# PE filler matmuls into the spare half of the x-product PSUM bank, with one group of gate matmuls issued earlier

A Trainium2 kernel in raw Bass, reviewed for correctness before it was run.

## The reference

~~~python
import numpy as np
import jax
import jax.numpy as jnp
def _softmax(x, axis=-1):
    return jax.nn.softmax(x, axis=axis)
def _gelu(x):
    return jax.nn.gelu(x, approximate=True)
def _silu(x):
    return jax.nn.silu(x)
def _sigmoid(x):
    return jax.nn.sigmoid(x)
def _layernorm(x, axis=-1, eps=1e-05):
    m = jnp.mean(x, axis=axis, keepdims=True)
    v = jnp.var(x, axis=axis, keepdims=True)
    return (x - m) / jnp.sqrt(v + eps)
def _scatter_add(tgt, idx, src, axis=0):
    return tgt.at[idx].add(src)
def _segment_sum(src, seg, n):
    return jax.ops.segment_sum(src, seg, n)
kernel_name = 'mk_cond_resid_d1_seqx_r4_6d75ab'
def setup_inputs(seed: int=0):
    np.random.seed(seed)
    _w = jnp.asarray
    def _rec_inputs():
        import jax
        import jax.numpy as jnp
        _rk = jax.random.key(seed)
        x = -0.000125 + 0.9999 * jax.random.normal(jax.random.fold_in(_rk, 1), (4, 512, 256), jnp.float32)
        _lenS = 512 - jax.random.randint(jax.random.fold_in(_rk, 7), (4,), 0, max(1, 512 // 4) + 1, jnp.int32)
        _lenS2 = 512 - jax.random.randint(jax.random.fold_in(_rk, 8), (4,), 0, max(1, 512 // 4) + 1, jnp.int32)
        cond_1024 = -0.00493535 + 1.00056 * jax.random.normal(jax.random.fold_in(_rk, 11), (4, 256), jnp.float32)
        return (x, cond_1024)
    x, cond_1024 = _rec_inputs()
    def _L0_cond_setup():
        import jax, jax.numpy as jnp
        import numpy as np
        D = 256
        H = 256
        N = 64
        T = 128
        def _lstm(x, h0, Wx, Wh, b):
            xW = jnp.einsum('ntd,dk->tnk', x, Wx) + b
            c0 = jnp.zeros_like(h0)
            Hdim = h0.shape[1]
            def step(carry, xw_t):
                prev_h, prev_c = carry
                a = xw_t + prev_h @ Wh
                i = jax.nn.sigmoid(a[:, 0:Hdim])
                f = jax.nn.sigmoid(a[:, Hdim:2 * Hdim])
                o = jax.nn.sigmoid(a[:, 2 * Hdim:3 * Hdim])
                g = jnp.tanh(a[:, 3 * Hdim:4 * Hdim])
                next_c = f * prev_c + i * g
                next_h = o * jnp.tanh(next_c)
                return ((next_h, next_c), next_h)
            _, hs = jax.lax.scan(step, (h0, c0), xW)
            return jnp.transpose(hs, (1, 0, 2))
        key = jax.random.key(seed)
        k1, k2, k3, k4 = jax.random.split(key, 4)
        x = jax.random.normal(k1, (N, T, D), dtype=jnp.float32)
        h0 = jax.random.normal(k2, (N, H), dtype=jnp.float32)
        Wx = jax.random.normal(k3, (D, 4 * H), dtype=jnp.float32) / np.sqrt(D)
        Wh = jax.random.normal(k4, (H, 4 * H), dtype=jnp.float32) / np.sqrt(H)
        b = jnp.zeros((4 * H,), dtype=jnp.float32)
        return {'x': x, 'h0': h0, 'Wx': Wx, 'Wh': Wh, 'b': b}
    _L0_cond_all = _L0_cond_setup()
    _L0_cond_in = {k: v for k, v in _L0_cond_all.items() if k in ('Wx', 'Wh', 'b')}
    del _L0_cond_all
    return {'x': x, 'cond_1024': cond_1024, 'L0_cond_Wx': _L0_cond_in['Wx'], 'L0_cond_Wh': _L0_cond_in['Wh'], 'L0_cond_b': _L0_cond_in['b']}
def reference(x, cond_1024, L0_cond_Wx, L0_cond_Wh, L0_cond_b):
    import jax
    import jax.numpy as jnp
    def _L0_cond_ref(x, h0, Wx, Wh, b):
        import jax, jax.numpy as jnp
        import numpy as np
        D = 256
        H = 256
        N = 64
        T = 128
        def _lstm(x, h0, Wx, Wh, b):
            xW = jnp.einsum('ntd,dk->tnk', x, Wx) + b
            c0 = jnp.zeros_like(h0)
            Hdim = h0.shape[1]
            def step(carry, xw_t):
                prev_h, prev_c = carry
                a = xw_t + prev_h @ Wh
                i = jax.nn.sigmoid(a[:, 0:Hdim])
                f = jax.nn.sigmoid(a[:, Hdim:2 * Hdim])
                o = jax.nn.sigmoid(a[:, 2 * Hdim:3 * Hdim])
                g = jnp.tanh(a[:, 3 * Hdim:4 * Hdim])
                next_c = f * prev_c + i * g
                next_h = o * jnp.tanh(next_c)
                return ((next_h, next_c), next_h)
            _, hs = jax.lax.scan(step, (h0, c0), xW)
            return jnp.transpose(hs, (1, 0, 2))
        return _lstm(x, h0, Wx, Wh, b)
    x = x + _L0_cond_ref(x, cond_1024, L0_cond_Wx, L0_cond_Wh, L0_cond_b)
    return x
_drawn_inputs = setup_inputs
def setup_inputs(seed=0):
    import zlib
    import numpy as np
    out = dict(_drawn_inputs(seed))
    spreads = {'L0_cond_b': (0.0, 0.1)}
    factors = {}
    for name, (base, spread) in spreads.items():
        noise = np.random.default_rng([zlib.crc32(name.encode()), seed]).standard_normal(out[name].shape)
        drawn = base * np.exp(spread * noise) if base else spread * noise
        out[name] = jnp.asarray(drawn.astype(out[name].dtype))
    for name, factor in factors.items():
        out[name] = (out[name] * factor).astype(out[name].dtype)
    return out
~~~

## The kernel before

This version passed the check below.

~~~python
import concourse.bass as bass
from concourse import mybir
from contextlib import ExitStack
def lstm_residual_kernel(nc: bass.Bass, x: bass.AP, cond: bass.AP, w_x: bass.AP, w_h: bass.AP, bias: bass.AP,
                         out: bass.AP):
    f32 = mybir.dt.float32
    ACT = mybir.ActivationFunctionType
    ALU = mybir.AluOpType
    N, T, D = x.shape
    Q, M, R = 4, 2, 32
    QD = M * R
    STEPS = R // N
    I, F, O, G = range(4)
    NG = w_h.shape[1] // D
    W = M * R
    BA, BB, BF, BO = range(4)
    ROWS = (BA, BB)
    GC = 4 * W
    AB = (BA, BB)
    CHUNKS = T // STEPS
    DMA = 16
    K = 3
    WIN = R + N
    X_PRODUCT_AT = (3, 4)
    X_PART_AT = STEPS - 2
    UNIT_COLUMNS = slice(GC - 4 * R, GC)
    ctx = ExitStack()
    with ctx:
        def sb(name, shape):
            return ctx.enter_context(nc.sbuf_tensor(name, shape, f32))
        def ps(name, shape):
            return ctx.enter_context(nc.psum_tensor(name, shape, f32))
        def sem(name):
            return ctx.enter_context(nc.semaphore(name))
        wx_raw = sb("wx_raw", [128, M, NG * D])
        wh_raw = sb("wh_raw", [128, M, NG * D])
        wx = sb("wx", [128, M, Q, GC])
        wh = sb("wh", [128, M, Q, GC])
        wh_o = sb("wh_o", [128, M, M, Q * R])
        bias_raw = sb("bias_raw", [128, NG, QD])
        bias_rows = sb("bias_rows", [128, GC])
        ident = sb("ident", [128, 128])
        h0_rows = sb("h0_rows", [128, QD])
        table_probe = sb("table_probe", [128, 2])
        h0_units = sb("h0_units", [128, QD])
        x_next = sb("x_next", [128, QD])
        x_units = sb("x_units", [128, QD])
        x_here = sb("x_here", [128, QD])
        x_part = sb("x_part", [128, GC])
        x_part_units = sb("x_part_units", [128, UNIT_COLUMNS.stop - UNIT_COLUMNS.start])
        tanh_f = sb("tanh_f", [128, M, N])
        tanh_o = sb("tanh_o", [128, M, N])
        half_d = sb("half_d", [128, M, N])
        scan_both = sb("scan_both", [128, M, 2 * K * N])
        scan_in = [scan_both[:, m, :] for m in range(M)]
        cell = sb("cell", [128, M, N, K])
        h_pad = sb("h_pad", [128, M, (STEPS + 1) * WIN])
        h_rows = sb("h_rows", [128, QD])
        y_rows = sb("y_rows", [128, QD])
        gates = {k: ps(f"gates{k}", [128, 512]) for k in ROWS}
        f_units = [ps(f"f_units{m}", [128, 512]) for m in range(M)]
        o_units = [ps(f"o_units{m}", [128, 512]) for m in range(M)]
        x_acc = ps("x_acc", [128, 512])
        a_bank = ps("a_bank", [128, 512])
        turned = {BA: a_bank[:, 0:W], BB: sb("turned_b", [128, W])[:]}
        tanh_c = [a_bank[:, W:W + N], sb("tanh_c1", [128, N])[:]]
        wx_loaded = [sem(f"wx_loaded{b}") for b in range(M)]
        wh_loaded = [sem(f"wh_loaded{b}") for b in range(M)]
        bias_loaded = sem("bias_loaded")
        h0_loaded = sem("h0_loaded")
        zeroed = sem("zeroed")
        ident_zeroed = sem("ident_zeroed")
        ident_made = sem("ident_made")
        wx_made = sem("wx_made")
        wh_made = sem("wh_made")
        bias_made = sem("bias_made")
        h0_turned = sem("h0_turned")
        x_next_loaded = sem("x_next_loaded")
        x_turned = sem("x_turned")
        x_here_loaded = sem("x_here_loaded")
        x_acc_done = sem("x_acc_done")
        x_part_made = sem("x_part_made")
        x_part_turned = sem("x_part_turned")
        h_turned_back = sem("h_turned_back")
        y_made = sem("y_made")
        y_stored = sem("y_stored")
        gates_done = {k: sem(f"gates_done{k}") for k in ROWS}
        gates_turned = {k: sem(f"gates_turned{k}") for k in ROWS}
        o_done = [sem(f"o_done{m}") for m in range(M)]
        f_done = [sem(f"f_done{m}") for m in range(M)]
        tanh_f_done = [sem(f"tanh_f_done{m}") for m in range(M)]
        forgotten = [sem(f"forgotten{m}") for m in range(M)]
        tanh_ig_done = [sem(f"tanh_ig_done{m}") for m in range(M)]
        kept_done = sem("kept_done")
        o_tanh_done = sem("o_tanh_done")
        cell_done = [sem(f"cell_done{m}") for m in range(M)]
        tanh_done = [sem(f"tanh_done{m}") for m in range(M)]
        h_done = [sem(f"h_done{m}") for m in range(M)]
        block = ctx.enter_context(nc.Block())
        def columns_of(k):
            return slice(k * W, (k + 1) * W)
        def h_at(m, t):
            at = (t % STEPS + 1) * WIN
            return h_pad[:, m, at:at + N]
        def h_stationary(m, t):
            start = STEPS * WIN if t == 0 else t * R
            return h_pad[:, m, start:start + R]
        def x_quadrant(ap, t0, q):
            return ap[:, bass.ds(t0, STEPS), q * QD:(q + 1) * QD].rearrange("n t c -> t n c")
        @block.sync
        def _(sp):
            def load_weights(raw, w, loaded):
                for b in range(M):
                    for q in range(Q):
                        at = q * QD + b * R
                        sp.dma_start(raw[q * R:(q + 1) * R, b, :], w[at:at + R, :]).then_inc(loaded[b], DMA)
            load_weights(wx_raw, w_x, wx_loaded)
            for q in range(Q):
                sp.dma_start(x_next[q * R:(q + 1) * R, :], x_quadrant(x, 0, q)).then_inc(x_next_loaded, DMA)
            load_weights(wh_raw, w_h, wh_loaded)
            def load_next(chunk):
                sp.wait_ge(x_turned, chunk)
                for q in range(Q):
                    sp.dma_start(x_next[q * R:(q + 1) * R, :],
                                 x_quadrant(x, chunk * STEPS, q)).then_inc(x_next_loaded, DMA)
            def load_here(chunk):
                for q in range(Q):
                    sp.dma_start(x_here[q * R:(q + 1) * R, :],
                                 x_quadrant(x, chunk * STEPS, q)).then_inc(x_here_loaded, DMA)
            def store(chunk):
                sp.wait_ge(y_made, chunk + 1)
                for q in range(Q):
                    sp.dma_start(x_quadrant(out, chunk * STEPS, q),
                                 y_rows[q * R:(q + 1) * R, :]).then_inc(y_stored, DMA)
                sp.wait_ge(y_stored, (chunk + 1) * (Q * DMA))
            load_next(1)
            load_here(0)
            with sp.Fori(0, CHUNKS - 2) as k:
                load_next(k + 2)
                store(k)
                load_here(k + 1)
            store(CHUNKS - 2)
            load_here(CHUNKS - 1)
            store(CHUNKS - 1)
        @block.gpsimd
        def _(pool):
            nc.gpsimd.memset(ident[:], 0.0).then_inc(ident_zeroed, 1)
            pool.wait_ge(ident_zeroed, 1)
            nc.gpsimd.affine_select(out=ident[:], in_=ident[:], compare_op=ALU.not_equal, fill=1.0, base=0,
                                    pattern=[[-1, 128]], channel_multiplier=1).then_inc(ident_made, 1)
        @block.scalar
        def _(act):
            for q in range(Q):
                act.dma_start(bias_raw[q * R:(q + 1) * R, :, :],
                              bias.rearrange("(g q c) -> q g c", g=NG, q=Q)[q:q + 1, :, :].broadcast_to(
                                  [R, NG, QD])).then_inc(bias_loaded, DMA)
            act.wait_ge(zeroed, 1)
            for q in range(Q):
                act.dma_start(h0_rows[q * R:q * R + N, :], cond[:, q * QD:(q + 1) * QD]).then_inc(h0_loaded, DMA)
            nc.scalar.activation(table_probe[:, 1:2], table_probe[:, 0:1], ACT.Tanh)
            act.wait_ge(zeroed, 2)
            def of_step(k, t):
                return turned[k].rearrange("p (g c) -> p g c", g=M)[:, :, t * N:(t + 1) * N]
            with act.Fori(0, T, STEPS) as t0:
                for t in range(STEPS):
                    now = t0 + (t + 1)
                    for m in range(M):
                        act.wait_ge(f_done[m], now)
                        nc.scalar.activation(tanh_f[:, m, :], f_units[m][:, t * N:(t + 1) * N], ACT.Tanh).then_inc(tanh_f_done[m], 1)
                        act.wait_ge(gates_turned[AB[m]], now)
                        gap = K * N - 1
                        at = K - 1
                        ig = scan_in[m][:, at:at + 2 * gap].rearrange("p (g c) -> p g c", g=2)[:, :, 0:K * (N - 1) + 1:K]
                        nc.scalar.activation(ig, of_step(AB[m], t), ACT.Tanh).then_inc(tanh_ig_done[m], 1)
                    for m in range(M):
                        act.wait_ge(o_done[m], now)
                        nc.scalar.activation(tanh_o[:, m, :], o_units[m][:, t * N:(t + 1) * N], ACT.Tanh).then_inc(o_tanh_done, 1)
                        act.wait_ge(cell_done[m], now)
                        nc.scalar.activation(tanh_c[m], cell[:, m, :, K - 1], ACT.Tanh, scale=0.5).then_inc(tanh_done[m], 1)
                    nc.scalar.activation(half_d[:], cell[:, :, :, K - 1], ACT.Copy, scale=0.5).then_inc(kept_done, 1)
        @block.vector
        def _(dve):
            def permute(made, raw, factor):
                nc.vector.tensor_scalar(made[:, :, columns_of(BF)], raw[:, F, :, :], 0.5 * factor, None, ALU.mult)
                pairs = made[:, :, BA * W:(BB + 1) * W].rearrange("p q (m g r) -> p q m g r", m=M, g=2)
                for place, (gate, half) in enumerate(((G, 1.0), (I, 0.5))):
                    nc.vector.tensor_scalar(pairs[:, :, :, place, :], raw[:, gate, :, :].rearrange("p q (m r) -> p q m r", m=M),
                                            half * factor, None, ALU.mult)
                return nc.vector.tensor_scalar(made[:, :, columns_of(BO)], raw[:, O, :, :], 0.5 * factor, None, ALU.mult)
            def make_wh_o(b):
                return nc.vector.tensor_scalar(wh_o[:, b, :, :].rearrange("p m (q r) -> p q m r", q=Q),
                                               wh_raw[:, b, O * D:(O + 1) * D].rearrange("p (q m r) -> p q m r", q=Q, m=M),
                                               0.25, None, ALU.mult)
            def permute_matrix(made, raw, b, factor, loaded):
                dve.wait_ge(loaded[b], Q * DMA)
                return permute(made[:, b, :, :], raw[:, b, :].rearrange("p (g q c) -> p g q c", g=NG, q=Q), factor)
            def make_x_part(chunk):
                dve.wait_ge(x_acc_done, chunk + 1)
                nc.vector.tensor_tensor(x_part[:], x_acc[:, 0:GC], bias_rows[:], ALU.add).then_inc(x_part_made, 1)
            def turn_x_part(chunk):
                dve.wait_ge(x_part_made, chunk + 1)
                nc.vector.transpose(x_part_units[:], x_part[:, UNIT_COLUMNS]).then_inc(x_part_turned, 1)
            nc.vector.memset(table_probe[:], 0.0)
            nc.vector.memset(h0_rows[:], 0.0).then_inc(zeroed, 1)
            nc.vector.memset(half_d[:], 0.0)
            for m in range(M):
                nc.vector.memset(scan_in[m][:, 0:K * N:K], 0.0)
                nc.vector.memset(scan_in[m][:, 1:K * N:K], 1.0)
                nc.vector.memset(scan_in[m][:, K * N:2 * K * N:K], 1.0)
            nc.vector.memset(h_pad[:], 0.0).then_inc(zeroed, 1)
            for b in range(M):
                permute_matrix(wx, wx_raw, b, 1.0, wx_loaded).then_inc(wx_made, 1)
            dve.wait_ge(x_next_loaded, Q * DMA)
            nc.vector.transpose(x_units[:], x_next[:]).then_inc(x_turned, 1)
            dve.wait_ge(bias_loaded, Q * DMA)
            permute(bias_rows[:].rearrange("p (q c) -> p q c", q=1),
                    bias_raw[:].rearrange("p g (q c) -> p g q c", q=1), 1.0).then_inc(bias_made, 1)
            permute_matrix(wh, wh_raw, 0, 0.5, wh_loaded).then_inc(wh_made, 1)
            make_wh_o(0).then_inc(wh_made, 1)
            dve.wait_ge(bias_made, 1)
            make_x_part(0)
            turn_x_part(0)
            permute_matrix(wh, wh_raw, 1, 0.5, wh_loaded).then_inc(wh_made, 1)
            make_wh_o(1).then_inc(wh_made, 1)
            dve.wait_ge(h0_loaded, Q * DMA)
            nc.vector.transpose(h0_units[:], h0_rows[:]).then_inc(h0_turned, 1)
            dve.wait_ge(h0_turned, 1)
            for m in range(M):
                nc.vector.tensor_scalar(h_at(m, -1), h0_units[:, m * R:m * R + N],
                                        2.0, None, ALU.mult).then_inc(h_done[m], 1)
            def turn_back(chunk):
                for m in range(M):
                    dve.wait_ge(h_done[m], chunk * STEPS + (STEPS + 1))
                nc.vector.transpose(h_rows[:], h_pad[:, :, WIN:].rearrange("p m (t c) -> p m t c", c=WIN)[:, :, :, 0:N]
                                    ).then_inc(h_turned_back, 1)
            def residual(chunk):
                dve.wait_ge(h_turned_back, chunk + 1)
                dve.wait_ge(x_here_loaded, (chunk + 1) * (Q * DMA))
                nc.vector.scalar_tensor_tensor(out=y_rows[:], in0=h_rows[:], scalar=0.5, in1=x_here[:],
                                               op0=ALU.mult, op1=ALU.add).then_inc(y_made, 1)
            def step(chunk, t, first, ahead):
                now = chunk * STEPS + (t + 1)
                if not first and t == 0:
                    turn_back(chunk - 1)
                if not first and t == 1:
                    residual(chunk - 1)
                if ahead and t == 2:
                    dve.wait_ge(x_next_loaded, (chunk + 2) * (Q * DMA))
                    nc.vector.transpose(x_units[:], x_next[:]).then_inc(x_turned, 1)
                if ahead and t == X_PART_AT:
                    make_x_part(chunk + 1)
                if ahead and t == X_PART_AT + 1:
                    turn_x_part(chunk + 1)
                def turn(k):
                    dve.wait_ge(gates_done[k], now)
                    nc.vector.transpose(turned[k], gates[k][:, 0:W]).then_inc(gates_turned[k], 1)
                def forget(m):
                    dve.wait_ge(tanh_f_done[m], now)
                    nc.vector.scalar_tensor_tensor(out=scan_in[m][:, K * N + K - 1:2 * K * N:K], in0=tanh_f[:, m, :], scalar=1.0,
                                                   in1=half_d[:, m, :], op0=ALU.add, op1=ALU.mult).then_inc(forgotten[m], 1)
                def update(m):
                    dve.wait_ge(forgotten[m], now)
                    dve.wait_ge(tanh_ig_done[m], now)
                    nc.vector.tensor_tensor_scan(cell[:, m, :, :].rearrange("p n k -> p (n k)"), scan_in[m][:, 0:K * N],
                                                 scan_in[m][:, K * N:2 * K * N], 0.0, ALU.mult,
                                                 ALU.add).then_inc(cell_done[m], 1)
                def hidden(m):
                    dve.wait_ge(tanh_done[m], now)
                    nc.vector.scalar_tensor_tensor(out=h_at(m, t), in0=tanh_o[:, m, :], scalar=1.0,
                                                   in1=tanh_c[m], op0=ALU.add,
                                                   op1=ALU.mult).then_inc(h_done[m], 1)
                turn(BA)
                forget(0)
                turn(BB)
                update(0)
                forget(1)
                update(1)
                hidden(0)
                hidden(1)
            for t in range(STEPS):
                step(0, t, True, True)
            with dve.Fori(1, CHUNKS - 1) as k:
                for t in range(STEPS):
                    step(k, t, False, True)
            for t in range(STEPS):
                step(CHUNKS - 1, t, False, False)
            turn_back(CHUNKS - 1)
            residual(CHUNKS - 1)
        @block.tensor
        def _(pe):
            def x_product(b, chunk):
                if b == 0:
                    pe.wait_ge(x_turned, chunk + 1)
                for q in range(Q):
                    last = nc.tensor.matmul(x_acc[q * R:(q + 1) * R, 0:GC], x_units[:, b * R:(b + 1) * R],
                                            wx[:, b, q, :], start=b == 0, stop=b == M - 1,
                                            tile_position=(0, q * R), skip_group_check=True)
                if b == M - 1:
                    last.then_inc(x_acc_done, 1)
            def inject(k):
                for q in range(Q):
                    nc.tensor.matmul(gates[k][q * R:(q + 1) * R, 0:W], ident[:, q * R:(q + 1) * R],
                                     x_part[:, columns_of(k)], start=True, stop=False,
                                     tile_position=(0, q * R), skip_group_check=True)
            def inject_units(bank, k, m):
                at = k * W + m * R - UNIT_COLUMNS.start
                for q in range(Q):
                    nc.tensor.matmul(bank[q * R:(q + 1) * R, 0:R], ident[:, q * R:(q + 1) * R],
                                     x_part_units[:, at:at + R], start=True, stop=False,
                                     tile_position=(0, q * R), skip_group_check=True)
            def inject_o(m):
                at = BO * W + m * R - UNIT_COLUMNS.start
                for p in range(Q // 2):
                    nc.tensor.matmul(o_units[m][p * 2 * R:(p + 1) * 2 * R, 0:R], ident[:, p * 2 * R:(p + 1) * 2 * R],
                                     x_part_units[:, at:at + R], start=True, stop=False,
                                     tile_position=(0, p * 2 * R), skip_group_check=True)
            def inject_early():
                for k in ROWS:
                    inject(k)
                for m in range(M):
                    inject_units(f_units[m], BF, m)
            def step(chunk, t, ahead):
                now = chunk * STEPS + (t + 1)
                def rows(b, k, columns=slice(0, W)):
                    for q in range(Q):
                        last = nc.tensor.matmul(gates[k][q * R:(q + 1) * R, columns], h_stationary(b, t),
                                                wh[:, b, q, k * W + columns.start:k * W + columns.stop],
                                                start=False, stop=b == M - 1,
                                                tile_position=(0, q * R), skip_group_check=True)
                    return last
                def units(b, bank, k, m):
                    at = k * W + m * R
                    for q in range(Q):
                        last = nc.tensor.matmul(bank[q * R:(q + 1) * R, t * N:(t + 1) * N], wh[:, b, q, at:at + R],
                                                h_at(b, t - 1), start=False, stop=b == M - 1,
                                                tile_position=(0, q * R), skip_group_check=True)
                    return last
                def o_part(b, m):
                    for p in range(Q // 2):
                        last = nc.tensor.matmul(o_units[m][p * 2 * R:(p + 1) * 2 * R, t * N:(t + 1) * N],
                                                wh_o[:, b, m, p * 2 * R:(p + 1) * 2 * R],
                                                h_at(b, t - 1), start=False, stop=b == M - 1,
                                                tile_position=(0, p * 2 * R), skip_group_check=True)
                    return last
                pe.wait_ge(h_done[0], now)
                rows(0, BA)
                units(0, f_units[0], BF, 0)
                pe.wait_ge(h_done[1], now)
                rows(1, BA).then_inc(gates_done[BA], 1)
                units(1, f_units[0], BF, 0).then_inc(f_done[0], 1)
                rows(0, BB)
                rows(1, BB).then_inc(gates_done[BB], 1)
                units(0, f_units[1], BF, 1)
                units(1, f_units[1], BF, 1).then_inc(f_done[1], 1)
                if t == 0:
                    for m in range(M):
                        inject_o(m)
                for m in range(M):
                    o_part(0, m)
                    o_part(1, m).then_inc(o_done[m], 1)
                if ahead and t in X_PRODUCT_AT:
                    x_product(X_PRODUCT_AT.index(t), chunk + 1)
                if ahead and t == STEPS - 1:
                    for k in ROWS:
                        pe.wait_ge(gates_turned[k], now)
                    for m in range(M):
                        pe.wait_ge(tanh_f_done[m], now)
                    pe.wait_ge(x_part_turned, chunk + 2)
                    inject_early()
            pe.wait_ge(wx_made, M)
            for b in range(M):
                x_product(b, 0)
            pe.wait_ge(ident_made, 1)
            pe.wait_ge(zeroed, 2)
            pe.wait_ge(x_part_turned, 1)
            inject_early()
            pe.wait_ge(wh_made, 2 * M)
            with pe.Fori(0, CHUNKS - 1) as k:
                for t in range(STEPS):
                    step(k, t, True)
            for t in range(STEPS):
                step(CHUNKS - 1, t, False)
_INS = ['x', 'cond_1024', 'L0_cond_Wx', 'L0_cond_Wh', 'L0_cond_b']
def kernel(**inputs):
    import numpy as _np
    import concourse.bacc as _bacc
    from concourse import mybir as _mybir
    from concourse.bass_utils import run_bass_kernel_spmd as _run
    nc = _bacc.Bacc("TRN2", target_bir_lowering=False, num_devices=1)
    arrays, args = {}, []
    for name in _INS:
        a = _np.ascontiguousarray(inputs[name])
        arrays[f"in_{name}_dram"] = a
        args.append(nc.dram_tensor(f"in_{name}_dram", a.shape, _mybir.dt.from_np(a.dtype), kind="ExternalInput").ap())
    shape = inputs["x"].shape
    args.append(nc.dram_tensor("out_dram", shape, _mybir.dt.float32, kind="ExternalOutput").ap())
    lstm_residual_kernel(nc, *args)
    r = _run(nc, [arrays], core_ids=[0])
    return r.results[0]["out_dram"]
~~~

## The change

The change keeps TensorE active through the part of each LSTM step where it would wait for the activation and vector chain, so that its clock stays up. It does this with a matmul of a zero stationary tile into the unused columns 256 to 511 of `x_acc`, and holds that filler back at the step where VectorE evacuates the bank. It also starts the first half of the `BB` gate product as soon as `h_done[0]` arrives, so that less work remains after `h_done[1]`.

~~~diff
--- before.py
+++ after.py
@@ -54,8 +54,9 @@
         scan_both = sb("scan_both", [128, M, 2 * K * N])
         scan_in = [scan_both[:, m, :] for m in range(M)]
         cell = sb("cell", [128, M, N, K])
         h_pad = sb("h_pad", [128, M, (STEPS + 1) * WIN])
+        zeros = sb("zeros", [128, R])
         h_rows = sb("h_rows", [128, QD])
         y_rows = sb("y_rows", [128, QD])
         gates = {k: ps(f"gates{k}", [128, 512]) for k in ROWS}
         f_units = [ps(f"f_units{m}", [128, 512]) for m in range(M)]
@@ -202,8 +203,10 @@
                 nc.vector.transpose(x_part_units[:], x_part[:, UNIT_COLUMNS]).then_inc(x_part_turned, 1)
             nc.vector.memset(table_probe[:], 0.0)
             nc.vector.memset(h0_rows[:], 0.0).then_inc(zeroed, 1)
             nc.vector.memset(half_d[:], 0.0)
+            nc.vector.memset(zeros[:], 0.0)
+            nc.vector.memset(x_acc[:], 0.0)
             for m in range(M):
                 nc.vector.memset(scan_in[m][:, 0:K * N:K], 0.0)
                 nc.vector.memset(scan_in[m][:, 1:K * N:K], 1.0)
                 nc.vector.memset(scan_in[m][:, K * N:2 * K * N:K], 1.0)
@@ -318,8 +321,11 @@
                 for k in ROWS:
                     inject(k)
                 for m in range(M):
                     inject_units(f_units[m], BF, m)
+            def keep_busy():
+                nc.tensor.matmul(x_acc[0:R, GC:2 * GC], zeros[:], wh[:, 0, 0, :], start=False, stop=True,
+                                 tile_position=(0, 0), skip_group_check=True)
             def step(chunk, t, ahead):
                 now = chunk * STEPS + (t + 1)
                 def rows(b, k, columns=slice(0, W)):
                     for q in range(Q):
@@ -344,12 +350,12 @@
                     return last
                 pe.wait_ge(h_done[0], now)
                 rows(0, BA)
                 units(0, f_units[0], BF, 0)
+                rows(0, BB)
                 pe.wait_ge(h_done[1], now)
                 rows(1, BA).then_inc(gates_done[BA], 1)
                 units(1, f_units[0], BF, 0).then_inc(f_done[0], 1)
-                rows(0, BB)
                 rows(1, BB).then_inc(gates_done[BB], 1)
                 units(0, f_units[1], BF, 1)
                 units(1, f_units[1], BF, 1).then_inc(f_done[1], 1)
                 if t == 0:
@@ -359,15 +365,22 @@
                     o_part(0, m)
                     o_part(1, m).then_inc(o_done[m], 1)
                 if ahead and t in X_PRODUCT_AT:
                     x_product(X_PRODUCT_AT.index(t), chunk + 1)
+                elif ahead and t == X_PART_AT:
+                    pe.wait_ge(x_part_made, chunk + 2)
+                    keep_busy()
+                elif t < STEPS - 1 or not ahead:
+                    keep_busy()
                 if ahead and t == STEPS - 1:
                     for k in ROWS:
                         pe.wait_ge(gates_turned[k], now)
                     for m in range(M):
                         pe.wait_ge(tanh_f_done[m], now)
                     pe.wait_ge(x_part_turned, chunk + 2)
                     inject_early()
+                    keep_busy()
+            pe.wait_ge(zeroed, 2)
             pe.wait_ge(wx_made, M)
             for b in range(M):
                 x_product(b, 0)
             pe.wait_ge(ident_made, 1)
~~~

## The check

The check is the build for the chip, then a run in the instruction-level simulator with its race detector on. The run must end, and the outputs must be finite and agree with the reference within bounds. The ways it can end:

A. it passes
B. a data race: two accesses to the same memory (SBUF, PSUM or DRAM) that nothing orders, a PSUM bank conflict among them
C. a semaphore race: a wait that different increments can meet, or an increment or clear that is not ordered with a wait and can change what the wait sees
D. deadlock or hang: instructions wait on each other for ever, whether the build finds the cycle, the simulator stops, or the run times out
E. NaN or inf turns up in an output or on the way
F. wrong values: finite, but they differ from the reference by more than the check allows
G. a read of memory that was never written or still holds another tile's data, or an access out of bounds
H. the build refuses the kernel: no space, an operand or instruction that the hardware rules do not allow, or a check of the builder such as low-precision accumulation
I. the chip stops the program with an error

## The review, before the run

**x_acc, the bank with a new writer.** `x_acc` is [128, 512] fp32, which is one whole bank. `x_product` writes columns 0:256 on all four quadrants, and `make_x_part` reads those columns on VectorE. `keep_busy` now writes `x_acc[0:R, GC:2 * GC]`, which is the same bank in quadrant 0. The bytes are disjoint from the read. The Trainium skill, "PSUM — Partial Sum Buffer", puts the hazard at bank × quadrant, so disjoint columns still collide. The kernel appears to know this: `turned[BB]` and `tanh_c[1]` sit in SBUF instead of in spare columns of `a_bank`.

Each `keep_busy` has to be ordered against `make_x_part(chunk + 1)`, which VectorE runs at the top of t = 6:

- t = 0, 1, 2: PE issues later `gates_done` increments, and VectorE's `turn` waits on them before t = 6. These are ordered.
- t = 3, 4: `x_product` runs instead of the filler.
- t = 6: `pe.wait_ge(x_part_made, chunk + 2)` places the filler after the read. `make_x_part(0)` gives 1 and `make_x_part(chunk + 1)` gives chunk + 2, so the count is right.
- t = 7: the filler follows `inject_early`, which waits on `x_part_turned`. It precedes the next chunk's gate matmuls. This is ordered.
- t = 5: the filler is the last PE instruction of the step, after `o_part(1, m).then_inc(o_done[m], 1)`, and carries no increment. VectorE reaches `make_x_part` through `hidden(1)` of t = 5, whose chain goes back only to `o_done[1]`. Its own wait, `dve.wait_ge(x_acc_done, chunk + 1)` inside the function, is met by the product at t = 4. The next PE increment after this filler is `gates_done[BA]` of t = 6, which VectorE awaits only in `turn(BA)`, after `make_x_part`.

So nothing orders the t = 5 PE write before the VectorE read of the same bank and quadrant. This begins in chunk 0 and repeats in every chunk with `ahead`. In time the filler probably finishes first, because two ACTIVATEs and two vector operations separate `o_done[1]` from the read. No semaphore guarantees that. This place deserves the least trust.

**Written bits and values.** `x_product(0)` clears the bank's bits with `start=True`. The filler uses `start=False`, so it clears nothing and cannot disturb the sum between t = 3 and t = 4. Its product is zero times finite `wh`, and columns 256:512 are never read. The `x_acc` memset removes NaN from any accumulation there.

**Initialisation.** The memsets of `zeros` and `x_acc` precede the `h_pad` memset that raises `zeroed` to 2. PE waits for 2 before its first `x_product`. `wh` is complete before the loop through `wh_made, 2 * M`.

**Moved `rows(0, BB)`.** It reads `h_stationary(0, t)`, which needs only `h_done[0]`. The previous `turn(BB)` feeds `gates_turned[BB]`, then ScalarE's `tanh_ig_done[1]`, then `update(1)`. That precedes `hidden(0)` and its `h_done[0]` increment. At t = 0 the earlier `inject_early` supplies the start. The accumulation order and final sum are unchanged, and `gates_done[BB]` still rides on the last matmul.

**Deadlock.** At t = 6 PE waits for `x_part_made`. VectorE needs only `x_acc_done` from t = 4 and its own earlier step to produce it, so there is no cycle. The early `zeroed` wait depends on memsets that wait for nothing.

**Semaphores.** `x_part_made` and `zeroed` each have one incrementing engine, and no count changes.

**Build rules.** The filler is [128, 32] by [128, 256] into 32 partitions at tile position (0, 0), the same form as `x_product`. PSUM stays at eight banks, and `zeros` adds 128 bytes per partition.

The remaining doubt is whether the detector judges PSUM by bank and by ordering, or only by bytes or actual overlap in time. The latter would let this pass.

Chances: A 0.30, B 0.62, C 0.01, D 0.02, E 0.01, F 0.01, G 0.01, H 0.01, I 0.01.

Forecast: B

## The result

The version failed with a data race.

~~~text
PsumBankConflict: PSUM bank conflict (core 0): DVE READ(x_acc) and the earlier PE WRITE(x_acc) both use PSUM bank 6, partitions 0-31, and nothing orders them: the earlier instruction is PE instruction #280 and engine DVE is only synchronized with PE instructions through #279. Two engines may not access one 2048-byte PSUM bank within the same 32-partition quadrant at the same time, reads included and whether or not their bytes overlap (here partitions 0-31 on PE and 0-127 on DVE): the bank is one single-ported RAM per partition and the hardware does not arbitrate. On trn2 the NEFF runs to completion and NRT reports TRAINIUM_NC_ERROR_TYPE_PSUM_COLLISION (NRT_EXEC_COMPLETED_WITH_ERR, code 1004), a colliding read can return corrupted data and a colliding Activation or DVE write is mostly dropped; measured for every pairing of a PE write, an Activation read or write and a DVE read or write in one block, clean across quadrants and across banks. Order the two with a semaphore wait, or put them on different banks. (neuron-cc's scheduler fences such pairs, in a pass concourse does not run; Tile serializes the accesses to each PSUM bank.)
Prior Instruction I-1232 :  PE Matmult out=[dt.float32@x_acc_set+256:[[512, 32], [1, 256]]] in=[dt.float32@wh_set:[[2048, 128], [1, 256]], dt.float32@zeros_set:[[32, 128], [1, 32]]] start_tensor_calc=False stop_tensor_calc=True tile_size=(128, 32) tile_position=(0, 0) 
Current Instruction I-522 : DVE TensorTensor wait:S[x_acc_done]>=2 out=[dt.float32@x_part_set:[[256, 128], [1, 256]]] in=[dt.float32@x_acc_set:[[512, 128], [1, 256]], dt.float32@bias_rows_set:[[256, 128], [1, 256]]] op=AluOpType.add  update:S[x_part_made]++1
~~~

## The repair

A later version passed the same check. Against the failing version:

~~~diff
--- before.py
+++ after.py
@@ -21,7 +21,7 @@
     DMA = 16
     K = 3
     WIN = R + N
-    X_PRODUCT_AT = (3, 4)
+    X_PRODUCT_AT = (4, 5)
     X_PART_AT = STEPS - 2
     UNIT_COLUMNS = slice(GC - 4 * R, GC)
     ctx = ExitStack()
~~~

## Why

The race is between the filler matmul that `keep_busy()` issues at t = 5 and the vector read of `x_acc` at t = 6. The tool names these two as the PE `Matmult` to `x_acc_set+256` and the DVE `TensorTensor` that waits on `S[x_acc_done]>=2`. That wait value belongs to `make_x_part(1)`, which the unrolled chunk 0 issues at t = 6.

The number in the message can be counted out, taking each matmul as one PE instruction:

- Before the loop, `x_product` gives 8 and `inject_early` gives 16, which is 24.
- Each step issues 32 gate matmuls and 8 from `o_part`. At t = 0 `inject_o` adds 4, for 44 in all.
- Steps 0, 1 and 2 add one filler each: 24 + 45 + 41 + 41 = 151.
- Steps 3 and 4 add four `x_product` matmuls each: 151 + 44 + 44 = 239.
- Step 5 issues 40, reaching 279, and then its filler, which is #280.

So #279 is the last matmul of `o_part(1, m).then_inc(o_done[m], 1)` for m = 1, and #280 is the filler behind it. ScalarE waits on `o_done[1]` before `tanh_o` and `tanh_c[1]`. VectorE's `hidden(1)` waits on `tanh_done[1]`. That chain carries PE progress through #279 and no further.

The wait inside the reader does not help. `dve.wait_ge(x_acc_done, chunk + 1)` is met by the last `x_product` matmul of t = 4, which is #239. The filler carries no increment, and the next PE increment is `gates_done[BA]` of t = 6. VectorE waits for that in `turn(BA)`, after `make_x_part`.

The bytes are disjoint: columns 256 to 511 are written and columns 0 to 255 are read. Both lie in one 2 KiB bank, and both touch partitions 0–31, so the rule by bank and quadrant applies. The line `pe.wait_ge(x_part_made, chunk + 2)` keeps the filler of t = 6 behind the read. Nothing kept the filler of t = 5 ahead of it.

The repair is the single line `X_PRODUCT_AT = (4, 5)`. With it, `if ahead and t in X_PRODUCT_AT` is true at t = 5, so the `elif` chain issues no filler there. The last PE access to the bank before the read is now the b = 1 product, and it carries `last.then_inc(x_acc_done, 1)`. The wait in `make_x_part` therefore covers every earlier PE write to `x_acc`.

A filler appears at t = 3 instead. It precedes the product in PE program order, so the same increment covers it. No filler falls between the two products, which are still adjacent steps. This is a real ordering and does not merely quiet the checker.

The moved `rows(0, BB)`, the `zeros` tile, the memset of `x_acc` and the added `pe.wait_ge(zeroed, 2)` have no part in the fault. All of them remain in the version that passed.

The message reports one conflict, the one in chunk 0. By the code the same pair recurs in every chunk with `ahead`, but no run shows that. Whether the filler speeds the kernel up is not shown either.

## On a chip

It could do harm: the Trainium skill's "PSUM — Partial Sum Buffer" page reports that a PE write and a VectorE read overlapping in one bank and quadrant raise `PSUM_COLLISION` and can corrupt the read, even at disjoint columns. By the code, two ACTIVATEs and `hidden(1)` lie between `o_done[1]` and the read, so the filler may well be finished by then, though no timing is shown. No semaphore ensures it, and no chip run is shown.

## The review in hindsight

The review was right, and it named the exact pair. The deciding step was to take the fillers one step at a time and ask which PE increment VectorE had already seen when it reaches `make_x_part`. For t = 5 it found that the chain "goes back only to `o_done[1]`" and that the function's own wait is "met by the product at t = 4". The tool's #279 and #280 say the same.

It also held to the rule by bank and quadrant when the bytes were disjoint, which is the ground of the message. Its remaining doubt, whether the detector goes by ordering or by overlap in time, was settled by the run: "nothing orders them".

One small flaw: it says that "two ACTIVATEs and two vector operations separate `o_done[1]` from the read". Of the vector operations before the read, `hidden(1)` alone depends on the `o_done[1]` of t = 5. `hidden(0)` waits on `tanh_done[0]`, which ScalarE produces before it waits for `o_done[1]`. This overstates the time margin a little and does not affect the forecast.

## What to carry to other kernels

When an instruction is added to a PSUM bank that another engine reads, check both directions: that the new access waits for the earlier reader, and that the later reader waits for an increment that fires once the new access is complete, such as one attached to that matmul or to a later matmul. Unused columns of a bank are not separate memory, because the conflict goes by bank and 32-partition quadrant. An instruction placed after the last increment of a step is not covered by any increment of that step, so waits that go back only to those increments, directly or through another engine, do not order a consumer after it. Check which access to the bank is the last before the read, and whether the semaphore that the reader awaits covers it; in the repaired version that access carries the increment itself.
